# Filler matmuls on the TensorEngine around the activation transposes of the layer-0 feed-forward block

A Trainium2 kernel in raw Bass, reviewed for correctness before it was run.

## The reference

~~~python
import numpy as np
import jax
import jax.numpy as jnp
def _softmax(x, axis=-1):
    return jax.nn.softmax(x, axis=axis)
def _gelu(x):
    return jax.nn.gelu(x, approximate=True)
def _silu(x):
    return jax.nn.silu(x)
def _sigmoid(x):
    return jax.nn.sigmoid(x)
def _layernorm(x, axis=-1, eps=1e-05):
    m = jnp.mean(x, axis=axis, keepdims=True)
    v = jnp.var(x, axis=axis, keepdims=True)
    return (x - m) / jnp.sqrt(v + eps)
def _scatter_add(tgt, idx, src, axis=0):
    return tgt.at[idx].add(src)
def _segment_sum(src, seg, n):
    return jax.ops.segment_sum(src, seg, n)
kernel_name = 'mk_xattn_ffn_d2_seqx_r8_52d185'
def setup_inputs(seed: int=0):
    np.random.seed(seed)
    _w = jnp.asarray
    def _rec_inputs():
        import jax
        import jax.numpy as jnp
        _rk = jax.random.key(seed)
        x = -0.0002928 + 1 * jax.random.normal(jax.random.fold_in(_rk, 1), (4, 256, 256), jnp.float32)
        _lenS = 256 - jax.random.randint(jax.random.fold_in(_rk, 7), (4,), 0, max(1, 256 // 4) + 1, jnp.int32)
        _lenS2 = 256 - jax.random.randint(jax.random.fold_in(_rk, 8), (4,), 0, max(1, 256 // 4) + 1, jnp.int32)
        _ctx_512P = jax.random.normal(jax.random.fold_in(_rk, 11), (4, 16, 64), jnp.float32)
        _ctx_512c = jax.random.dirichlet(jax.random.fold_in(_rk, 511), 0.3 * jnp.ones((16,), jnp.float32), (4, 256))
        _ctx_512t = jnp.einsum('bsk,bkd->bsd', _ctx_512c, _ctx_512P)
        _ctx_512t = _ctx_512t * jax.lax.rsqrt(jnp.mean(jnp.square(_ctx_512t)) + 1e-12) * 0.953939
        ctx_512 = 0.000227908 + 0.99994 * (_ctx_512t + 0.3 * jax.random.normal(jax.random.fold_in(_rk, 611), (4, 256, 64), jnp.float32))
        _validS = jnp.arange(256)[None, :] < _lenS[:, None]
        _validS2 = jnp.arange(256)[None, :] < _lenS2[:, None]
        _causal = jnp.tril(jnp.ones((256, 256), dtype=bool))
        mask_SxS2_bk1 = jnp.broadcast_to(_validS2[0:1, :], (256, 256))
        mask_BxS2_bf0 = jnp.logical_not(jnp.ones((4, 256), dtype=bool))
        return (x, ctx_512, mask_SxS2_bk1, mask_BxS2_bf0)
    x, ctx_512, mask_SxS2_bk1, mask_BxS2_bf0 = _rec_inputs()
    def _L0_xattn_setup():
        import jax, jax.numpy as jnp
        import numpy as np
        B, S, L = (2, 128, 128)
        DIM_Q, H, K, D_C, D_CQ, R = (256, 16, 128, 64, 192, 64)
        def _rope_tables(length, dim):
            inv = 1.0 / 10000.0 ** (jnp.arange(0, dim, 2, dtype=jnp.float32) / dim)
            f = jnp.arange(length, dtype=jnp.float32)[:, None] * inv[None, :]
            sin = jnp.repeat(jnp.sin(f), 2, axis=-1)
            cos = jnp.repeat(jnp.cos(f), 2, axis=-1)
            return (sin, cos)
        def _rotate_half(x):
            half = x.shape[-1] // 2
            return jnp.concatenate([-x[..., half:], x[..., :half]], axis=-1)
        def _apply_rope(x, sin, cos):
            return x * cos + _rotate_half(x) * sin
        key = jax.random.key(seed)
        ks = jax.random.split(key, 8)
        return {'hidden_q': jax.random.normal(ks[0], (B, S, DIM_Q), jnp.float32), 'kv_c': jax.random.normal(ks[1], (B, L, D_C), jnp.float32), 'Wq': jax.random.normal(ks[2], (H * K, DIM_Q), jnp.float32) / np.sqrt(DIM_Q).astype(np.float32), 'w_kc_q': jax.random.normal(ks[3], (H, K, D_CQ), jnp.float32) / np.sqrt(K).astype(np.float32), 'w_kc_kv': jax.random.normal(ks[4], (H, K, D_C), jnp.float32) / np.sqrt(K).astype(np.float32), 'W_qr': jax.random.normal(ks[5], (H, D_CQ, R), jnp.float32) / np.float32(np.sqrt(D_CQ) * np.sqrt(R)), 'W_kr': jax.random.normal(ks[6], (H, D_C, R), jnp.float32) / np.sqrt(D_C).astype(np.float32), 'Wo': jax.random.normal(ks[7], (DIM_Q, H * K), jnp.float32) / np.sqrt(H * K).astype(np.float32)}
    _L0_xattn_all = _L0_xattn_setup()
    _L0_xattn_in = {k: v for k, v in _L0_xattn_all.items() if k in ('Wq', 'w_kc_q', 'w_kc_kv', 'W_qr', 'W_kr', 'Wo')}
    del _L0_xattn_all
    def _L0_ffn_setup():
        import jax, jax.numpy as jnp
        import numpy as np
        FP8_MAX = 448.0
        def _fp8_matmul(x2d, w):
            scale_x = jnp.maximum(jnp.max(jnp.abs(x2d)) / FP8_MAX, 1e-06)
            scale_w = jnp.maximum(jnp.max(jnp.abs(w)) / FP8_MAX, 1e-06)
            x8 = (x2d / scale_x).astype(jnp.float8_e4m3fn)
            w8 = (w / scale_w).astype(jnp.float8_e4m3fn)
            out = jnp.matmul(x8.astype(x2d.dtype), w8.astype(x2d.dtype).T)
            return out * (scale_x * scale_w)
        key = jax.random.key(seed)
        k1, k2, k3 = jax.random.split(key, 3)
        dim = 256
        B, S = (4, 256)
        x = jax.random.normal(k1, (B, S, dim), dtype=jnp.float32)
        std = 0.5 * dim ** (-0.5)
        w_fc = jax.random.normal(k2, (4 * dim, dim), dtype=jnp.float32) * std
        w_proj = jax.random.normal(k3, (dim, 4 * dim), dtype=jnp.float32) * std
        return {'x': x, 'w_fc': w_fc, 'w_proj': w_proj}
    _L0_ffn_all = _L0_ffn_setup()
    _L0_ffn_in = {k: v for k, v in _L0_ffn_all.items() if k in ('w_fc', 'w_proj')}
    del _L0_ffn_all
    def _L1_xattn_setup():
        import jax, jax.numpy as jnp
        import numpy as np
        B, S, H = (8, 256, 64)
        key = jax.random.key(seed)
        kq, kk, kqc, kwq, kwk = jax.random.split(key, 5)
        q = jax.random.normal(kq, (B, S, H), dtype=jnp.float32)
        k = jax.random.normal(kk, (B, S, H), dtype=jnp.float32)
        qc_score = jax.random.uniform(kqc, (B, S, S), dtype=jnp.float32)
        attn_mask = jnp.triu(jnp.ones((S, S), dtype=bool), k=1)
        key_padding_mask = jnp.zeros((B, S), dtype=bool)
        scale = 1.0 / np.sqrt(H)
        Wq = jax.random.normal(kwq, (H, H), dtype=jnp.float32) * scale
        Wk = jax.random.normal(kwk, (H, H), dtype=jnp.float32) * scale
        bq = jnp.zeros((H,), dtype=jnp.float32)
        bk = jnp.zeros((H,), dtype=jnp.float32)
        return {'q': q, 'k': k, 'attn_mask': attn_mask, 'key_padding_mask': key_padding_mask, 'qc_score': qc_score, 'Wq': Wq, 'bq': bq, 'Wk': Wk, 'bk': bk}
    _L1_xattn_all = _L1_xattn_setup()
    _L1_xattn_in = {k: v for k, v in _L1_xattn_all.items() if k in ('Wq', 'bq', 'Wk', 'bk')}
    del _L1_xattn_all
    def _L1_ffn_setup():
        import jax, jax.numpy as jnp
        import numpy as np
        B, T, D, FF = (4, 256, 256, 704)
        EPS = 1e-06
        def rmsnorm(x, w):
            var = jnp.mean(jnp.square(x), axis=-1, keepdims=True)
            return x * jax.lax.rsqrt(var + EPS) * w
        key = jax.random.key(seed)
        ks = jax.random.split(key, 9)
        s = 0.02
        return {'hidden_states': jax.random.normal(ks[0], (B, T, D), jnp.float32), 'w_router': jax.random.normal(ks[1], (D,), jnp.float32) * s, 'b_router': jnp.zeros((), jnp.float32), 'norm1_w': jnp.ones((D,), jnp.float32), 'wv': jax.random.normal(ks[2], (D, D), jnp.float32) * s, 'bv': jnp.zeros((D,), jnp.float32), 'wo': jax.random.normal(ks[3], (D, D), jnp.float32) * s, 'norm2_w': jnp.ones((D,), jnp.float32), 'w_gate': jax.random.normal(ks[4], (D, FF), jnp.float32) * s, 'w_up': jax.random.normal(ks[5], (D, FF), jnp.float32) * s, 'w_down': jax.random.normal(ks[6], (FF, D), jnp.float32) * s}
    _L1_ffn_all = _L1_ffn_setup()
    _L1_ffn_in = {k: v for k, v in _L1_ffn_all.items() if k in ('w_router', 'b_router', 'norm1_w', 'wv', 'bv', 'wo', 'norm2_w', 'w_gate', 'w_up', 'w_down')}
    del _L1_ffn_all
    return {'x': x, 'ctx_512': ctx_512, 'mask_SxS2_bk1': mask_SxS2_bk1, 'mask_BxS2_bf0': mask_BxS2_bf0, 'L0_xattn_Wq': _L0_xattn_in['Wq'], 'L0_xattn_w_kc_q': _L0_xattn_in['w_kc_q'], 'L0_xattn_w_kc_kv': _L0_xattn_in['w_kc_kv'], 'L0_xattn_W_qr': _L0_xattn_in['W_qr'], 'L0_xattn_W_kr': _L0_xattn_in['W_kr'], 'L0_xattn_Wo': _L0_xattn_in['Wo'], 'L0_ffn_w_fc': _L0_ffn_in['w_fc'], 'L0_ffn_w_proj': _L0_ffn_in['w_proj'], 'L1_xattn_Wq': _L1_xattn_in['Wq'], 'L1_xattn_bq': _L1_xattn_in['bq'], 'L1_xattn_Wk': _L1_xattn_in['Wk'], 'L1_xattn_bk': _L1_xattn_in['bk'], 'L1_ffn_w_router': _L1_ffn_in['w_router'], 'L1_ffn_b_router': _L1_ffn_in['b_router'], 'L1_ffn_norm1_w': _L1_ffn_in['norm1_w'], 'L1_ffn_wv': _L1_ffn_in['wv'], 'L1_ffn_bv': _L1_ffn_in['bv'], 'L1_ffn_wo': _L1_ffn_in['wo'], 'L1_ffn_norm2_w': _L1_ffn_in['norm2_w'], 'L1_ffn_w_gate': _L1_ffn_in['w_gate'], 'L1_ffn_w_up': _L1_ffn_in['w_up'], 'L1_ffn_w_down': _L1_ffn_in['w_down']}
def reference(x, ctx_512, mask_SxS2_bk1, mask_BxS2_bf0, L0_xattn_Wq, L0_xattn_w_kc_q, L0_xattn_w_kc_kv, L0_xattn_W_qr, L0_xattn_W_kr, L0_xattn_Wo, L0_ffn_w_fc, L0_ffn_w_proj, L1_xattn_Wq, L1_xattn_bq, L1_xattn_Wk, L1_xattn_bk, L1_ffn_w_router, L1_ffn_b_router, L1_ffn_norm1_w, L1_ffn_wv, L1_ffn_bv, L1_ffn_wo, L1_ffn_norm2_w, L1_ffn_w_gate, L1_ffn_w_up, L1_ffn_w_down):
    import jax
    import jax.numpy as jnp
    def _L0_xattn_ref(hidden_q, kv_c, Wq, w_kc_q, w_kc_kv, W_qr, W_kr, Wo):
        import jax, jax.numpy as jnp
        import numpy as np
        B, S, L = (2, 128, 128)
        DIM_Q, H, K, D_C, D_CQ, R = (256, 16, 128, 64, 192, 64)
        def _rope_tables(length, dim):
            inv = 1.0 / 10000.0 ** (jnp.arange(0, dim, 2, dtype=jnp.float32) / dim)
            f = jnp.arange(length, dtype=jnp.float32)[:, None] * inv[None, :]
            sin = jnp.repeat(jnp.sin(f), 2, axis=-1)
            cos = jnp.repeat(jnp.cos(f), 2, axis=-1)
            return (sin, cos)
        def _rotate_half(x):
            half = x.shape[-1] // 2
            return jnp.concatenate([-x[..., half:], x[..., :half]], axis=-1)
        def _apply_rope(x, sin, cos):
            return x * cos + _rotate_half(x) * sin
        Bv, Sv, _ = hidden_q.shape
        _, Lv, _ = kv_c.shape
        q_hk = (hidden_q @ Wq.T).reshape(Bv, Sv, H, K)
        q_big = jnp.einsum('bshk,hkq->bshq', q_hk, w_kc_q)
        sin_q, cos_q = _rope_tables(Sv, D_CQ)
        q_big = _apply_rope(q_big, sin_q[None, :, None, :], cos_q[None, :, None, :])
        sin_k, cos_k = _rope_tables(Lv, D_C)
        kv_r = _apply_rope(kv_c, sin_k[None], cos_k[None])
        q_r = jnp.einsum('bshq,hqr->bhsr', q_big, W_qr)
        k_r = jnp.einsum('bld,hdr->bhlr', kv_r, W_kr)
        scores = jnp.einsum('bhsr,bhlr->bhsl', q_r, k_r)
        attn = jax.nn.softmax(scores, axis=-1)
        ctx_c = jnp.einsum('bhsl,bld->bhsd', attn, kv_r)
        ctx_lat = jnp.einsum('bhsd,hkd->bhsk', ctx_c, w_kc_kv)
        ctx = ctx_lat.transpose(0, 2, 1, 3).reshape(Bv, Sv, H * K)
        return ctx @ Wo.T
    def _L0_ffn_ref(x, w_fc, w_proj):
        import jax, jax.numpy as jnp
        import numpy as np
        FP8_MAX = 448.0
        def _fp8_matmul(x2d, w):
            scale_x = jnp.maximum(jnp.max(jnp.abs(x2d)) / FP8_MAX, 1e-06)
            scale_w = jnp.maximum(jnp.max(jnp.abs(w)) / FP8_MAX, 1e-06)
            x8 = (x2d / scale_x).astype(jnp.float8_e4m3fn)
            w8 = (w / scale_w).astype(jnp.float8_e4m3fn)
            out = jnp.matmul(x8.astype(x2d.dtype), w8.astype(x2d.dtype).T)
            return out * (scale_x * scale_w)
        shape = x.shape
        x2d = x.reshape(-1, shape[-1])
        h = _fp8_matmul(x2d, w_fc)
        h = jnp.square(jax.nn.relu(h))
        out = _fp8_matmul(h, w_proj)
        return out.reshape(*shape[:-1], -1)
    def _L1_xattn_ref(q, k, attn_mask, key_padding_mask, qc_score, Wq, bq, Wk, bk):
        import jax, jax.numpy as jnp
        import numpy as np
        B, S, H = (8, 256, 64)
        qp = jnp.einsum('bsh,oh->bso', q, Wq) + bq
        kp = jnp.einsum('bth,oh->bto', k, Wk) + bk
        scaling = jnp.asarray(float(H) ** (-0.5), dtype=qp.dtype)
        scores = jnp.einsum('bsh,bth->bst', qp, kp) * scaling
        scores = scores * qc_score
        mask = attn_mask[None, :, :] | key_padding_mask[:, None, :]
        scores = jnp.where(mask, -jnp.inf, scores)
        return jax.nn.softmax(scores, axis=-1)
    def _L1_ffn_ref(hidden_states, w_router, b_router, norm1_w, wv, bv, wo, norm2_w, w_gate, w_up, w_down):
        import jax, jax.numpy as jnp
        import numpy as np
        B, T, D, FF = (4, 256, 256, 704)
        EPS = 1e-06
        def rmsnorm(x, w):
            var = jnp.mean(jnp.square(x), axis=-1, keepdims=True)
            return x * jax.lax.rsqrt(var + EPS) * w
        x = hidden_states
        scores = jnp.einsum('btd,d->bt', x, w_router) + b_router
        routed = jax.nn.sigmoid(scores) > 0.5
        h1 = rmsnorm(x, norm1_w)
        v = jnp.einsum('btd,de->bte', h1, wv) + bv
        attn = jnp.einsum('bte,ed->btd', v, wo)
        h = x + attn
        h2 = rmsnorm(h, norm2_w)
        mlp = jnp.einsum('btf,fd->btd', jax.nn.silu(h2 @ w_gate) * (h2 @ w_up), w_down)
        processed = h + mlp
        return jnp.where(routed[..., None], processed, x)
    x = x + _L0_xattn_ref(_layernorm(x, axis=-1), ctx_512, L0_xattn_Wq, L0_xattn_w_kc_q, L0_xattn_w_kc_kv, L0_xattn_W_qr, L0_xattn_W_kr, L0_xattn_Wo)
    x = x + _L0_ffn_ref(_layernorm(x, axis=-1), L0_ffn_w_fc, L0_ffn_w_proj)
    x = x + _L1_xattn_ref(ctx_512, ctx_512, mask_SxS2_bk1, mask_BxS2_bf0, _layernorm(x, axis=-1), L1_xattn_Wq, L1_xattn_bq, L1_xattn_Wk, L1_xattn_bk)
    x = x + _L1_ffn_ref(_layernorm(x, axis=-1), L1_ffn_w_router, L1_ffn_b_router, L1_ffn_norm1_w, L1_ffn_wv, L1_ffn_bv, L1_ffn_wo, L1_ffn_norm2_w, L1_ffn_w_gate, L1_ffn_w_up, L1_ffn_w_down)
    return x
_drawn_inputs = setup_inputs
def setup_inputs(seed=0):
    import zlib
    import numpy as np
    out = dict(_drawn_inputs(seed))
    spreads = {'L1_xattn_bq': (0.0, 0.8),
     'L1_xattn_bk': (0.0, 2.0),
     'L1_ffn_norm1_w': (1.0, 0.6),
     'L1_ffn_bv': (0.0, 0.8),
     'L1_ffn_norm2_w': (1.0, 0.6)}
    factors = {'L1_xattn_Wq': 6.352,
     'L1_xattn_Wk': 6.177,
     'L1_ffn_w_router': 3.039,
     'L1_ffn_w_gate': 8.0,
     'L1_ffn_w_up': 7.945,
     'L1_ffn_w_down': 7.992}
    for name, (base, spread) in spreads.items():
        noise = np.random.default_rng([zlib.crc32(name.encode()), seed]).standard_normal(out[name].shape)
        drawn = base * np.exp(spread * noise) if base else spread * noise
        out[name] = jnp.asarray(drawn.astype(out[name].dtype))
    for name, factor in factors.items():
        out[name] = (out[name] * factor).astype(out[name].dtype)
    return out
~~~

## The kernel before

This version passed the check below.

Parts that the change does not touch are left out, as marked.

~~~python
from contextlib import ExitStack
import concourse.bass as bass
from concourse import mybir
ALU = mybir.AluOpType
ACT = mybir.ActivationFunctionType
AX = mybir.AxisListType.X
F32 = mybir.dt.float32
F32R = mybir.dt.float32r
BF16 = mybir.dt.bfloat16
U16 = mybir.dt.uint16
U8 = mybir.dt.uint8
ABSMAX = bass.bass_isa.ReduceOp.absmax
P = 128
B, S, D = 4, 256, 256
TOK = B * S
NT = TOK // P
DK = D // P
H, K, DC, DCQ, R = 16, 128, 64, 192, 64
PAIRS = H // 2
RT = 2 * DCQ // P
CH = 512
FF0 = 4 * D
# ... lines 23 to 27 left out
MASKED = -1.5e38
NUNIT = 2 * B
SLOTS = 12
OUT_BANK = (0, 7, 2, 1)
AHEAD = 4
PREPS = 4
PROBS = 3
QK_BANK = (0, 2, 1, 3)
QSTEPS = 2 * RT
ALLQ = PAIRS * QSTEPS
GROUPS = 2 * PAIRS
STEP = SLOTS // 2
UNIT_AT = {0: 0, 1: 1, 3: 2, 4: 3}
TURN_AFTER = 3
CONTEXT_AT = 17
LAST = STEP * (GROUPS - 1) + CONTEXT_AT + 3
LAST_PAIR = SLOTS * PAIRS
PREP_AT = (1, 5, 7, 11)
SCALE_AT = LAST_PAIR - SLOTS + 3
CAST_AT = LAST_PAIR - 1
# ... lines 48 to 56 left out
HALF = DCQ // 2
Q_BANK = (0, 1, 3, 4, 5, 6)
PIECE = 512
W8_PIECES = 2 * DK * FF0 // PIECE
C_WQ = 0
C_KCQ = C_WQ + 2 * D
C_KCKV = C_KCQ + 2 * DCQ
C_WO = C_KCKV + 2 * DC
C_QR = C_WO + 2 * D
C_KR = C_QR + 2 * DCQ
BLOB = C_KR + P
NBLOB = 2
A_ID = 0
A_CN = A_ID + P
A_SN = A_CN + 2 * DC
CA = A_SN + 2 * DC
B_CQ = 0
B_SQ = B_CQ + RT * S
CB = B_SQ + RT * S
M_N1, M_N2, M_BV, M_BQ, M_BK, M_BR = 0, 2, 4, 6, 7, 8
CM = 9
def build(nc, x, ctx_t, ctx_n, blob, const_a, const_b, wq1_t, wk1_t, attn_mask, key_mask,
          w_fc_t, w_proj_t, small, w_router, wv_t, wo, w_gate, w_up, w_down, out):
    with ExitStack() as ctx:
        def sb(name, shape, dt=F32):
            return ctx.enter_context(nc.sbuf_tensor(name, shape, dt))
        def sem(name):
            return ctx.enter_context(nc.semaphore(name))
# ... lines 85 to 135 left out
        with ExitStack() as loop_only:
            def part(name, shape, dt=F32R):
                return loop_only.enter_context(nc.sbuf_tensor(name, shape, dt))
# ... lines 139 to 176 left out
        bank = [ctx.enter_context(nc.psum_tensor(f"bank{i}", [P, 512], F32)) for i in range(8)]
# ... lines 178 to 938 left out
        def _(pe):
# ... lines 940 to 994 left out
                    pe.wait_ge(w1_parts, 2 * f + 2)
                if m in (0, RT):
                    pe.wait_ge(turned_copied, 2 * c + 2)
                if m > QSTEPS:
                    pe.wait_ge(rot_ready, m)
                elif m == QSTEPS:
                    pe.wait_ge(kv_ready, 1)
                for k in range(DK):
                    ins = product(q_bank(m)[:], [w[:, k, r * P:(r + 1) * P] for w in w1[f % 2]],
                                  [w[:, k, c * CH:(c + 1) * CH] for w in xnT], k == 0, k == DK - 1)
                ins.then_inc(q_ready, 1)
            def latent_u(n, shared):
                f = n // 2
                low, _, rz = rots(n)
                pe.wait_ge(joined, RT * n + 2 + shared)
                if shared:
                    pe.matmul(pu[:], wqk[f % 2][:, P:2 * P], rz[:, 0, :], start=False, stop=True).then_inc(u_ready, 1)
                    return
                pe.wait_ge(wqk_ready, f + 1)
                if n:
                    pe.wait_ge(u_copied, n)
                for h in range(2):
                    ins = pe.matmul(pu[h * DC:(h + 1) * DC, :], wqk[f % 2][:, h * DC:(h + 1) * DC], low[:, h, :],
                                    start=True, stop=False)
                ins.then_inc(u_ready, 1)
            def scores(n):
                g, b = n // NUNIT, n % NUNIT // 2
                pe.wait_ge(u_copied, 2 * g + b // 2 + 1)
                if n:
                    pe.wait_ge(probs_ready, n)
                else:
                    pe.wait_ge(rot_ready, 4)
                for st in range(2):
                    at = (b % 2) * S + st * P
                    for h in range(2):
                        lo, hi = h * DC, (h + 1) * DC
                        ins = pe.matmul(pS[h][:, st * S:(st + 1) * S], uT[b // 2][lo:hi, at:at + P],
                                        ktmp[lo:hi, b * S:(b + 1) * S], start=True, stop=True)
                        if st == 1:
                            ins.then_inc(scores_ready, 1)
            def turn_probs(n):
                pe.wait_ge(normed, n + 1)
                if n:
                    pe.wait_ge(probsT_copied, n)
                else:
                    pe.wait_ge(rot_ready, QSTEPS)
                for lt in range(2):
                    for st in range(2):
                        ins = pe.transpose(pT[:, lt * S + st * P:lt * S + (st + 1) * P],
                                           prob[n % PROBS][:, st, lt * P:(lt + 1) * P], ident)
                ins.then_inc(probsT_ready, 1)
            def context(n):
                b = n % B
                pe.wait_ge(probsT_copied, 2 * n + 2)
                if n >= 2:
                    pe.wait_ge(cT_copied, n - 1)
                for lt in range(2):
                    for h in range(2):
                        ins = pe.matmul(pV[b % 2][h * DC:(h + 1) * DC, 0:S], kva[:, 2 * b + lt, :], probT[h][:, lt, :],
                                        start=(lt == 0), stop=(lt == 1))
                ins.then_inc(pv_ready, 1)
            def project(t, f):
                return pe.matmul(bank[OUT_BANK[t // 2]][:, t % 2 * D:(t % 2 + 1) * D], cT[:, f, t * P:(t + 1) * P],
                                 wkvo[:, f, :], start=(f == 0 and t % 2 == 0), stop=(f == PAIRS - 1 and t % 2 == 1))
            def project_ahead(n):
                t, f = n // (PAIRS - 1), n % (PAIRS - 1)
                if f == 0:
                    pe.wait_ge(cT_copied, B * (PAIRS - 1) + t // 2 + 1 - B)
                if n == 0:
                    pe.wait_ge(rot_ready, ALLQ)
                    pe.wait_ge(wkvo_ready, PAIRS)
                if f == 0 and t == 2:
                    pe.wait_ge(wscale_ready, 1)
                if f == 0 and t == 4:
                    pe.wait_ge(u_copied, GROUPS)
                if f == 0 and t == 6:
                    pe.wait_ge(probs_ready, NUNIT * PAIRS - 1)
                project(t, f)
            def project_last(i):
                pe.wait_ge(cT_copied, B * (PAIRS - 1) + i + 1)
                for t in (2 * i, 2 * i + 1):
                    ins = project(t, PAIRS - 1)
                ins.then_inc(attn_ready, 1)
            prep(0, 0)
            prep(0, 1)
            pe.wait_ge(d_id, 16)
            turn(0, lambda t: xn[:, t, :], norm_ready, 0, (0, 1))
            prep(0, 2)
            latent_q(0)
            turn(0, lambda t: xn[:, t, :], norm_ready, 0, (2, 3))
            for m in range(1, RT):
                latent_q(m)
            prep(0, 3)
            prep(1, 0)
            for m in range(RT, QSTEPS):
                latent_q(m)
            turn_keys()
            prep(1, 1)
            latent_u(0, 0)
            latent_u(0, 1)
            prep(1, 2)
            prep(1, 3)
            for s in range(SLOTS, LAST + 1):
                m, f, slot = s // 2, s // SLOTS, s % SLOTS
                if unit_at(s) is not None and unit_at(s) % 2 == 0:
                    if unit_at(s) == 0:
                        pe.wait_ge(kv_ready, 2)
                    scores(unit_at(s))
                if s % 2 == 0 and m < ALLQ:
                    latent_q(m)
                if s % 2 == 1 and m // RT - 1 < GROUPS:
                    n = m // RT - 1
                    if m % RT < 2:
                        latent_u(n, m % RT)
                if slot in PREP_AT and f + 1 < PAIRS:
                    prep(f + 1, PREP_AT.index(slot))
                if s == SCALE_AT:
                    pe.wait_ge(wmax_ready, 2)
                    pe.wait_ge(wkvo_ready, PAIRS)
                    pe.transpose(pW[:, 0:P], pad, ident).then_inc(wmax_turned, 1)
                if s == SCALE_AT + 3:
                    pe.wait_ge(wdiag_ready, 1)
                    pe.matmul(pW[:, P:P + 2], ones, wdiag[:], start=True, stop=True).then_inc(wmax_here, 1)
                if s >= LAST_PAIR:
                    for n in range(AHEAD * (s - LAST_PAIR), AHEAD * (s - LAST_PAIR + 1)):
                        if n < 6 * (PAIRS - 1):
                            project_ahead(n)
                if s > LAST - AHEAD:
                    for n in range(AHEAD * (s - LAST + AHEAD - 1), AHEAD * (s - LAST + AHEAD)):
                        if n < 2 * (PAIRS - 1):
                            project_ahead(6 * (PAIRS - 1) + n)
                if last_pair_at(s) is not None:
                    project_last(last_pair_at(s))
                if batch_at(s) is not None:
                    if batch_at(s) == 0:
                        pe.wait_ge(kva_ready, 1)
                    context(batch_at(s))
                if unit_at(s - TURN_AFTER) is not None:
                    turn_probs(unit_at(s - TURN_AFTER))
            project_last(B - 1)
            pe.wait_ge(x1_ready, B)
            def keep_busy(n, spare):
                for _ in range(n):
                    pe.matmul(bank[spare][:], ident16[:], wfc8[:, 0, 0:CH], start=True, stop=True)
            def largest_everywhere(n, w):
                pe.wait_ge(pad_ready, n)
                pe.transpose(bank[n - 1][:, 0:P], pad, ident).then_inc(turned_max, 1)
                pe.wait_ge(cast_ready, n)
                pe.matmul(bank[n + 1][:, 0:w], ones, cast[:, 0:w], start=True, stop=True).then_inc(everywhere, 1)
            def turn_x8(t):
                c = t // 4
                pe.wait_ge(x8_ready, t + 1)
                for k in range(DK):
                    ins = pe.transpose(bank[4 + 2 * c + k][:].bitcast(BF16)[:, t % 4 * P:(t % 4 + 1) * P],
                                       x8[:, t, k * P:(k + 1) * P], ident16[:])
                if t % 4 == 3:
                    ins.then_inc(x8T_ready, 1)
            def qk_scores(b):
                for a in range(2):
                    t = 2 * b + a
                    ins = pe.matmul(bank[QK_BANK[b]][:, a * S:(a + 1) * S], proj1[:, 0, t * P:(t + 1) * P],
                                    proj1[:, 1, b * S:(b + 1) * S], start=True, stop=True)
                ins.then_inc(qk_ready, 1)
            def expand(n):
                c, ft = n // FT0, n % FT0
                if ft == 0:
                    pe.wait_ge(x8T_copied, 2 * c + 2)
                if n >= 4:
                    pe.wait_ge(z_copied, n - 3)
                else:
                    pe.wait_ge(qk_copied, 4 + QK_BANK.index(n) + 1)
                for k in range(DK):
                    ins = pe.matmul(bank[n % 4][:], wfc8[:, k, ft * P:(ft + 1) * P],
                                    x8T[:, k, c * CH:(c + 1) * CH], start=(k == 0), stop=(k == DK - 1))
                ins.then_inc(z_ready, 1)
            pe.wait_ge(d_wqk1, 32)
            pe.wait_ge(ctx1_here, 16)
            for i in range(2):
                for c in range(2):
                    pe.matmul(bank[4 + 2 * i + c][0:HK1, :], wqk1[:, i, :], ctx1[:, c * CH:(c + 1) * CH],
                              start=True, stop=True).then_inc(qk_ready, 1)
            pe.wait_ge(d_wvo, 32)
            for m in range(DK):
                for k in range(DK):
                    ins = pe.matmul(vo_bank(m), wvs[:, k, m * P:(m + 1) * P], wos[:, k, :],
                                    start=(k == 0), stop=(k == DK - 1))
                ins.then_inc(vo_ready, 1)
            largest_everywhere(1, 2)
            pe.wait_ge(bvb_ready, 1)
            pe.wait_ge(vo_copied, 1)
            for k in range(DK):
                ins = pe.matmul(vo_bank(2), bvb[:, k, :], wos[:, k, :], start=(k == 0), stop=(k == DK - 1))
            ins.then_inc(vo_ready, 1)
            pe.wait_ge(w8_ready, W8_PIECES)
            pe.wait_ge(vo_copied, 2)
            pe.wait_ge(qk_copied, 4)
            pe.wait_ge(ident16_ready, 1)
            qk_scores(0)
            pe.wait_ge(inv_ready, 1)
            qk_scores(1)
            turn_x8(0)
            pe.wait_ge(vo_copied, 3)
            qk_scores(2)
            for t in range(1, 4):
                turn_x8(t)
            qk_scores(3)
            for n in range(4):
                expand(n)
            for t in range(4, NT):
                turn_x8(t)
            for n in range(4, 2 * FT0):
                expand(n)
            largest_everywhere(2, 4)
            pe.wait_ge(qk_copied, 8)
            pe.wait_ge(hscale_ready, 1)
            keep_busy(10, 3)
            def contract(t):
                pe.wait_ge(h8_ready, t + 1)
                if t >= 2:
                    pe.wait_ge(x2_ready, t - 1)
                for ft in range(FT0):
                    ins = pe.matmul(bank[6 + t % 2][:, 0:D], h8[:, ft, t * P:(t + 1) * P], wpr8[:, ft, :],
                                    start=(ft == 0), stop=(ft == FT0 - 1))
                ins.then_inc(mlp_ready, 1)
            def turn_norm(c):
                turn(1, lambda t: xn[:, t, :], norm_ready, NT, (2 * c, 2 * c + 1))
            def attend(c):
                pe.wait_ge(turned_copied, 6 + 4 * c)
                for t in range(4 * c, 4 * c + 4):
                    for k in range(DK):
                        ins = pe.matmul(res_bank(t)[:, 0:D], tailT[:, k, t * P:(t + 1) * P], wvo[:, k, :],
                                        start=(k == 0), stop=(k == DK - 1))
                    ins.then_inc(res_ready, 1)
            contract(0)
            for t in range(1, 5):
                keep_busy(6, 3)
                contract(t)
            keep_busy(32, 3)
            contract(5)
            keep_busy(16, 3)
            contract(6)
            keep_busy(4, 3)
            turn_norm(0)
            attend(0)
            contract(7)
            pe.wait_ge(wgu_ready, 2)
            keep_busy(14, 4)
            turn(2, atbuf, h2_ready, 0, (0, 1))
            pe.wait_ge(h_ready, 4)
            for n in range(2 * FT1):
                c, ft = n // FT1, n % FT1
                if ft == 0:
                    pe.wait_ge(turned_copied, 8 + 4 * c)
                m = min(P, FF1 - ft * P)
                if n >= 2:
                    pe.wait_ge(act_ready, n - 1)
                gate, up = bank[2 * (n % 2)][0:m, :], bank[2 * (n % 2) + 1][P - m:P, :]
                for i in range(2 * DK):
                    (o, w), k = ((gate, wg), (up, wu))[i % 2 if m < P else i // DK], i // 2 if m < P else i % DK
                    if n == 3 and i == DK:
                        pe.wait_ge(x2_ready, NT)
                        turn_norm(1)
                    ins = pe.matmul(o, w[:, k, ft * P:ft * P + m], tailT[:, k, c * CH:(c + 1) * CH],
                                    start=(k == 0), stop=(k == DK - 1))
                ins.then_inc(gate_ready, 1)
                if n == 3:
                    attend(1)
                if n == 5:
                    turn(2, atbuf, h2_ready, 0, (2, 3))
            for t in range(NT):
                pe.wait_ge(act_ready, FT1 * (t // 4 + 1))
                if t >= 4:
                    pe.wait_ge(y_ready, t - 3)
                else:
                    pe.wait_ge(turned_copied, 12)
                    pe.wait_ge(h_ready, NT)
                for ft in range(FT1):
                    m = min(P, FF1 - ft * P)
                    ins = pe.matmul(bank[4 + t % 4][:, 0:D], gatedT(ft, t * P, P), wd[0:m, ft, :],
                                    start=(ft == 0), stop=(ft == FT1 - 1))
                ins.then_inc(down_ready, 1)
def tables(np):
    def sincos(dim):
        expo = np.arange(0, dim, 2, dtype=np.float32) / np.float32(dim)
        inv = (1 / (10000.0 ** expo.astype(np.float64)).astype(np.float32)).astype(np.float32)
        f = np.repeat(np.arange(S, dtype=np.float32)[:, None] * inv[None, :], 2, axis=1).astype(np.float64)
        return np.sin(f).astype(np.float32), np.cos(f).astype(np.float32)
    sin_q, cos_q = sincos(DCQ)
    own, rest = np.arange(DC), np.tile(np.arange(DC, HALF), 2)
    cos_t, sin_t = cos_q.T, sin_q.T
    cos_rows = [np.concatenate([cos_t[i], cos_t[i + HALF]]) for i in (own, own, rest)]
    sin_rows = [np.concatenate([sin_t[i + HALF], -sin_t[i]]) for i in (own, own, rest)]
    const_b = np.concatenate(cos_rows + sin_rows, axis=1)
    sin_k, cos_k = sincos(DC)
    sign = np.where(np.arange(DC) < DC // 2, np.float32(-1), np.float32(1))
    sin_k = sin_k * sign
    row = lambda a: a.reshape(2, P, DC).transpose(1, 0, 2).reshape(P, 2 * DC)
    const_a = np.concatenate([np.eye(P, dtype=np.float32), row(cos_k), row(sin_k)], axis=1)
    return np.ascontiguousarray(const_a), np.ascontiguousarray(const_b)
def kernel(x, ctx_512, mask_SxS2_bk1, mask_BxS2_bf0, L0_xattn_Wq, L0_xattn_w_kc_q, L0_xattn_w_kc_kv,
           L0_xattn_W_qr, L0_xattn_W_kr, L0_xattn_Wo, L0_ffn_w_fc, L0_ffn_w_proj, L1_xattn_Wq, L1_xattn_bq,
           L1_xattn_Wk, L1_xattn_bk, L1_ffn_w_router, L1_ffn_b_router, L1_ffn_norm1_w, L1_ffn_wv, L1_ffn_bv,
           L1_ffn_wo, L1_ffn_norm2_w, L1_ffn_w_gate, L1_ffn_w_up, L1_ffn_w_down):
    import numpy as np
    import concourse.bacc as bacc
    from concourse.bass_utils import run_bass_kernel_spmd
    a = np.asarray
    by_col = a(ctx_512).reshape(TOK, DC).T
    def paired(w):
        return w.reshape(PAIRS, 2, w.shape[1], w.shape[2]).transpose(0, 2, 1, 3).reshape(PAIRS, w.shape[1], -1)
    wq = paired(a(L0_xattn_Wq).reshape(H, K, D))
    wo_t = paired(a(L0_xattn_Wo).T.reshape(H, K, D))
    def diagonal(w):
        heads = w.reshape(PAIRS, 2, w.shape[1], w.shape[2])
        o = np.zeros((PAIRS, 2, w.shape[1], 2, w.shape[2]), np.float32)
        for h in range(2):
            o[:, h, :, h, :] = heads[:, h]
        return o.reshape(PAIRS, 2 * w.shape[1], 2 * w.shape[2])
    quarters = np.arange(2 * DCQ).reshape(2, 2, HALF)
    rows = np.concatenate([quarters[:, :, :DC].reshape(-1), quarters[:, :, DC:].transpose(1, 0, 2).reshape(-1)])
    blob = np.concatenate([wq, paired(a(L0_xattn_w_kc_q)), paired(a(L0_xattn_w_kc_kv)), wo_t,
                           diagonal(a(L0_xattn_W_qr).transpose(0, 2, 1))[:, :, rows],
                           diagonal(a(L0_xattn_W_kr).transpose(0, 2, 1))], axis=2)
    small = np.zeros((P, CM), np.float32)
    small[:, M_N1:M_N1 + 2] = a(L1_ffn_norm1_w).reshape(DK, P).T
    small[:, M_N2:M_N2 + 2] = a(L1_ffn_norm2_w).reshape(DK, P).T
    small[:, M_BV:M_BV + 2] = a(L1_ffn_bv).reshape(DK, P).T
    small[:HK1, M_BQ] = a(L1_xattn_bq)
    small[:HK1, M_BK] = a(L1_xattn_bk)
    small[:, M_BR] = a(L1_ffn_b_router)
    const_a, const_b = tables(np)
    arrays = {
        "x": a(x).reshape(TOK, D), "ctx_t": by_col, "ctx_n": a(ctx_512).reshape(TOK, DC), "blob": blob,
        "const_a": const_a, "const_b": const_b, "wq1_t": a(L1_xattn_Wq).T, "wk1_t": a(L1_xattn_Wk).T,
        "attn_mask": a(mask_SxS2_bk1), "key_mask": a(mask_BxS2_bf0), "w_fc_t": a(L0_ffn_w_fc).T,
        "w_proj_t": a(L0_ffn_w_proj).T, "small": small, "w_router": a(L1_ffn_w_router), "wv_t": a(L1_ffn_wv).T,
        "wo": a(L1_ffn_wo), "w_gate": a(L1_ffn_w_gate), "w_up": a(L1_ffn_w_up), "w_down": a(L1_ffn_w_down),
    }
    arrays = {name: np.ascontiguousarray(v) for name, v in arrays.items()}
    nc = bacc.Bacc("TRN2", target_bir_lowering=False, num_devices=1)
    args = {name: nc.dram_tensor(f"in_{name}", v.shape, mybir.dt.from_np(v.dtype), kind="ExternalInput").ap()
            for name, v in arrays.items()}
    out = nc.dram_tensor("out", (TOK, D), F32, kind="ExternalOutput").ap()
    build(nc, **args, out=out)
    r = run_bass_kernel_spmd(nc, [{f"in_{name}": v for name, v in arrays.items()}], core_ids=[0])
    return r.results[0]["out"].reshape(B, S, D)
~~~

## The change

The TensorEngine waits on other engines while the quantised activations `x8` are produced and turned, so its clock can drop before the large `expand` matmuls begin. The change fills those gaps with throwaway products from the existing `keep_busy` helper: six before the first `turn_x8` and four before each later one. The products go to PSUM bank 6, whose earlier contents have been copied out by then, and their results are never used. The aim is to enter `expand` with a warm array and shorten the feed-forward block.

~~~diff
--- before.py
+++ after.py
@@ -1191,17 +1191,20 @@
             pe.wait_ge(ident16_ready, 1)
             qk_scores(0)
             pe.wait_ge(inv_ready, 1)
             qk_scores(1)
+            keep_busy(6, 6)
             turn_x8(0)
             pe.wait_ge(vo_copied, 3)
             qk_scores(2)
             for t in range(1, 4):
+                keep_busy(4, 6)
                 turn_x8(t)
             qk_scores(3)
             for n in range(4):
                 expand(n)
             for t in range(4, NT):
+                keep_busy(4, 6)
                 turn_x8(t)
             for n in range(4, 2 * FT0):
                 expand(n)
             largest_everywhere(2, 4)
~~~

## The check

The check is the build for the chip, then a run in the instruction-level simulator with its race detector on. The run must end, and the outputs must be finite and agree with the reference within bounds. The ways it can end:

A. it passes
B. a data race: two accesses to the same memory (SBUF, PSUM or DRAM) that nothing orders, a PSUM bank conflict among them
C. a semaphore race: a wait that different increments can meet, or an increment or clear that is not ordered with a wait and can change what the wait sees
D. deadlock or hang: instructions wait on each other for ever, whether the build finds the cycle, the simulator stops, or the run times out
E. NaN or inf turns up in an output or on the way
F. wrong values: finite, but they differ from the reference by more than the check allows
G. a read of memory that was never written or still holds another tile's data, or an access out of bounds
H. the build refuses the kernel: no space, an operand or instruction that the hardware rules do not allow, or a check of the builder such as low-precision accumulation
I. the chip stops the program with an error

## The review, before the run

**What the new code does.** `keep_busy(n, spare)` issues n matmuls into `bank[spare][:]`, each with `start=True, stop=True`. Every one overwrites all 128 partitions and all 512 fp32 columns of that bank. All new calls use `spare = 6`.

**Operands.** The products read `ident16` and `wfc8[:, 0, 0:CH]`. `pe.wait_ge(w8_ready, W8_PIECES)` and `pe.wait_ge(ident16_ready, 1)` stand before the first new call. Shapes and dtypes match the later calls that already passed. Safe.

**Earlier use of bank 6.** The layer-1 projections write `bank[4 + 2 * i + c]`, which is banks 4 to 7. `pe.wait_ge(qk_copied, 4)` follows before `qk_scores(0)`, so their readers are done. The vo products are issued while banks 4 to 7 still hold those projections, so `vo_bank(0)` and `vo_bank(1)` must lie elsewhere. The wait `vo_copied, 3` just before `qk_scores(2)` suggests that `vo_bank(2)` is bank 1. No open reader of bank 6 is visible.

**Semaphores.** `keep_busy` neither waits nor increments. All counts (`x8_ready`, `x8T_ready`, `z_ready`, `qk_ready`) are unchanged, so no new deadlock or semaphore race arises. PE work is only delayed.

**Other engines on bank 6.** The copy of the second token half out of banks 6 and 7 is released by `x8T_ready`, incremented at `t % 4 == 3`. For t = 7 that comes after the last filler, and the following `expand` calls write banks 0 to 3. No PE write overlaps that copy. Repeated PE writes to one bank in program order already occur in `keep_busy(10, 3)`.

**First token half, t = 0..3.** Here c = 0, so `bank[4 + 2 * c + k]` is bank 4 or 5. The fillers at bank 6 touch nothing live. Safe.

**Second token half, t = 4..7: least trust.** Here c = 1, so `bank[4 + 2 * c + k]` is bank 6 for k = 0 and bank 7 for k = 1. Four turns gather in one bank at bf16 columns `t % 4 * P:(t % 4 + 1) * P`. They are copied out only after t = 7.

- t = 4: the filler runs, then the turn writes bank 6 columns 0..127.
- t = 5: `keep_busy(4, 6)` overwrites the whole bank, losing t = 4. The turn writes columns 128..255.
- t = 6: the filler destroys t = 4 and 5. The turn writes columns 256..383.
- t = 7: the filler destroys t = 4, 5 and 6. The turn writes columns 384..511 and signals `x8T_ready`.

Only the last 128 columns of bank 6 are right. `x8T[:, 0, 512:896]` receives filler, so features 0..127 are wrong for 384 of 1024 tokens. Bank 7 is intact.

**Finite or not.** Each filler word is 1.0 times a quantised weight, held as fp32. If `wfc8` is bf16 or narrower, the low half-word is zero. The bf16 view is then zero in even columns and `wfc8[:, 0, j // 2]` in odd columns j. These are finite, and every byte has been written, so neither NaN nor an unwritten read follows.

**Size of the error.** Half the contraction of `expand` is wrong for those tokens. In odd columns the filler is itself a column of `wfc8`, so h gets a large self-product at the matching output. Squared ReLU enlarges it, and the shared maximum behind `hscale_ready` then coarsens the quantisation for all tokens. The error continues through the layer norm, the router threshold and the scaled-up gated MLP. This is far beyond rounding.

**No detector sees it.** All conflicting writes are in order on one engine. The Trainium skill's page "PSUM — Partial Sum Buffer" says a first-in-group matmul overwrites its output, and that such bookkeeping mistakes raise no error. Only the comparison with the reference catches this.

Chances: A 2%, B 3%, C 0.5%, D 0.5%, E 2%, F 90%, G 1%, H 0.5%, I 0.5%.

Forecast: F

## The result

The version gave wrong values.

~~~text
output 0 (4, 256, 256): relative error 6.303e-01 (under 2e-2 is asked for); farthest at (2, 37, 232): -208.31948852539062 for 4.882741928100586
~~~

## The repair

A later version passed the same check. Against the failing version:

~~~diff
--- before.py
+++ after.py
@@ -1186,30 +1186,29 @@
                 ins = pe.matmul(vo_bank(2), bvb[:, k, :], wos[:, k, :], start=(k == 0), stop=(k == DK - 1))
             ins.then_inc(vo_ready, 1)
             pe.wait_ge(w8_ready, W8_PIECES)
             pe.wait_ge(vo_copied, 2)
             pe.wait_ge(qk_copied, 4)
             pe.wait_ge(ident16_ready, 1)
             qk_scores(0)
             pe.wait_ge(inv_ready, 1)
             qk_scores(1)
+            pe.wait_ge(vo_copied, 3)
             keep_busy(6, 6)
             turn_x8(0)
-            pe.wait_ge(vo_copied, 3)
             qk_scores(2)
             for t in range(1, 4):
                 keep_busy(4, 6)
                 turn_x8(t)
             qk_scores(3)
             for n in range(4):
                 expand(n)
             for t in range(4, NT):
-                keep_busy(4, 6)
                 turn_x8(t)
             for n in range(4, 2 * FT0):
                 expand(n)
             largest_everywhere(2, 4)
             pe.wait_ge(qk_copied, 8)
             pe.wait_ge(hscale_ready, 1)
             keep_busy(10, 3)
             def contract(t):
                 pe.wait_ge(h8_ready, t + 1)
~~~

## Which parts matter

Each of these was run through the same check:

- only the part of the repair at lines 1195 to 1197 (from `keep_busy(6, 6)`) of the failing version: gave wrong values, as before
- only the part of the repair at lines 1206 to 1206 (from `keep_busy(4, 6)`) of the failing version: passed the check

## Why

**The fault.** It lies in the second new loop body: `for t in range(4, NT):` with `keep_busy(4, 6)` before `turn_x8(t)`. The helper writes `bank[spare][:]` with `start=True, stop=True`, so each product overwrites all 512 fp32 words of bank 6 on all 128 partitions.

`turn_x8` writes `bank[4 + 2 * c + k]` with `c = t // 4`. For t = 4 to 7, c is 1, so k = 0 goes to bank 6 and k = 1 to bank 7. Four turns gather side by side at bf16 columns `t % 4 * P:(t % 4 + 1) * P`. The release comes only under `if t % 4 == 3`, with `x8T_ready`, so bank 6 must keep three finished blocks while the later turns run.

**Order of events, all on the TensorEngine.**
- t = 4: filler, then columns 0..127. Nothing is lost yet.
- t = 5: the filler destroys t = 4, then columns 128..255 are written.
- t = 6: the filler destroys t = 4 and 5, then columns 256..383 are written.
- t = 7: the filler destroys t = 4, 5 and 6, then columns 384..511 are written and `x8T_ready` rises.

The copy therefore takes filler values for tokens 512..895 in the first 128 features, which are half of the contraction in `expand`. These are rows of `wfc8[:, 0, 0:CH]` seen through a bf16 view; the check reported wrong finite values, not NaN or inf.

**The tool message.** The farthest element is (2, 37, 232). Its token is 2 * 256 + 37 = 549, which lies in t = 4, one of the three lost blocks. A value of -208 against 4.88 is no rounding error. The writes are matmuls and transposes in order on the TensorEngine, so the race detector had nothing to report.

**The repair.** Removing `keep_busy(4, 6)` from the loop over `range(4, NT)` cures the fault: no filler now writes bank 6 between the turns of the second half. The part run with only this removal passed.

Moving `pe.wait_ge(vo_copied, 3)` ahead of `keep_busy(6, 6)` has no bearing on the failure. Run alone it gave wrong values as before, and the version without it passed. The fillers kept at t = 0 to 3 did no harm in the passing runs; those turns use banks 4 and 5.

**What is not settled.** The runs remove the filler at all four trips together. By the count above the one at t = 4 does no harm, but keeping only that one was not run. No run shows how much of the 6.303e-01 comes directly from the 384 tokens and how much through the quantisation scale derived from the shared maximum. The definition of `vo_bank` is left out, so why the wait was moved cannot be told. No timing is shown, so whether the fillers help is unknown.

## On a chip

Yes, a chip should lose the same three blocks and give wrong values. By the Trainium skill's page "PSUM — Partial Sum Buffer", a matmul that opens a group overwrites its output and PSUM writes land in issue order, and the chip raises no error for it. Nothing shown ran on a chip.

## The review in hindsight

The forecast F was right, and for the cause that the part runs confirm. The deciding step was to evaluate `bank[4 + 2 * c + k]` for both values of c instead of only the first: c = 0 gives banks 4 and 5, c = 1 gives 6 and 7. Noticing that the four turns share a bank until `t % 4 == 3` then made each later filler destructive.

Its token range 512..895 contains token 549, where the tool found the largest error. It also argued against a race by the single engine and against NaN by the finite filler, which fits the result.

The placing of `vo_bank` was inferred from waits because the definition is left out. The passing part run, which kept the early fillers and the old wait, bears out that bank 6 was free there. No real flaw shows.

## What to carry to other kernels

When a change adds writes to a scratch PSUM bank inside a loop, evaluate every bank index in that loop for every trip; a bank that is free in the first half of the work may hold results in the second. A bank that gathers several outputs before one release is live from its first write until the copy has finished, not only at the signal. Overwrites in order on one engine can pass the race detector, as here, so check the index arithmetic and compare with the reference.
